# A change to a kernel

A Trainium2 kernel in raw Bass. Each change is traced through the code before it is run; then its result is given, and at the end why.

## The inputs

The reference program's inputs, by name, type and shape:

~~~text
x: float32 [8, 256, 256]
ctx_1024: float32 [8, 256, 256]
mask_BxS2_bf1: bool [8, 256]
mask_BxSxS2_bf1: bool [8, 256, 256]
L0_xattn_Wq: float32 [256, 256]
L0_xattn_Wk: float32 [256, 256]
L0_xattn_Wv: float32 [256, 256]
L0_xattn_Wo: float32 [256, 256]
L0_xattn_bo: float32 [256]
L0_ffn_Wq: float32 [256, 256]
L0_ffn_bq: float32 [256]
L0_ffn_Wk: float32 [256, 256]
L0_ffn_bk: float32 [256]
L0_ffn_Wv: float32 [256, 256]
L0_ffn_bv: float32 [256]
L0_ffn_Wo: float32 [256, 256]
L0_ffn_bo: float32 [256]
L0_ffn_router_w: float32 [256, 1]
L0_ffn_router_b: float32 [1]
L0_ffn_W1: float32 [4, 256, 1024]
L0_ffn_b1: float32 [4, 1024]
L0_ffn_W2: float32 [4, 1024, 256]
L0_ffn_b2: float32 [4, 256]
L0_ffn_ln1_g: float32 [256]
L0_ffn_ln1_b: float32 [256]
L0_ffn_ln2_g: float32 [256]
L0_ffn_ln2_b: float32 [256]
~~~

## The kernel

This version passes the check below. Parts that the changes do not touch are left out, as marked.

~~~python
import numpy as np
import concourse.bass as bass
from concourse import mybir
from contextlib import ExitStack
F32 = mybir.dt.float32
BF16 = mybir.dt.bfloat16
U8 = mybir.dt.uint8
I32 = mybir.dt.int32
ALU = mybir.AluOpType
ACT = mybir.ActivationFunctionType
AX = mybir.AxisListType
P = 128
BATCH, SEQ, E = 8, 256, 256
HEADS, HD = 16, 16
DFF, EXPERTS = 1024, 4
TT = SEQ // P
KC = E // P
GROUPS, GH = 4, 4
TERMS = 6
SHIFT_ROW = TERMS * HD
# ... lines 21 to 24 left out
SCALE = float(HD) ** -0.5
EPS = 1e-5
# ... lines 27 to 33 stand in the diff
VECS = ("bo0", "bv1", "bo1", "ln1g", "ln1b", "ln2g", "ln2b", "rw", "b2_0", "b2_1", "b2_2", "b2_3")
def build(nc, io):
    ctx = ExitStack()
    with ctx:
        def sb(name, shape, dt=F32):
            return ctx.enter_context(nc.sbuf_tensor(name, shape, dt))
        def sem(name):
            return ctx.enter_context(nc.semaphore(name))
        def dram(name, shape, dt):
            return nc.dram_tensor(name, shape, dt, kind="Internal").ap()
        w_attn = sb("w_attn", [P, 8, KC, E])
        vec = sb("vec", [P, len(VECS), E])
        ident = sb("ident", [P, P])
        ident_bf = sb("ident_bf", [P, P], BF16)
        bias_qk = sb("bias_qk", [P, 2, KC])
        tri_ones = sb("tri_ones", [P, 2, P])
        rb_sb = sb("rb_sb", [P, 1])
        pad_sb = sb("pad_sb", [P, BATCH * TT], U8)
        w1 = sb("w1", [P, EXPERTS, KC, DFF])
        w2 = sb("w2", [P, EXPERTS, MC, E])
# ... lines 54 to 57 left out
        xb = view(0, 2).rearrange("p (s t e) -> p s t e", s=2, t=TT)
        cb = view(2, 2).rearrange("p (s t e) -> p s t e", s=2, t=TT)
        xT = view(4, 2).rearrange("p (s t e) -> p s t e", s=2, t=KC)
        cT = view(6, 2).rearrange("p (s t e) -> p s t e", s=2, t=KC)
        full = view(8, 2).rearrange("p (s t e) -> p s t e", s=2, t=KC)
        rest = view(10, 2).rearrange("p (s t e) -> p s t e", s=2, t=KC)
        parts = view(12, 3).bitcast(BF16).rearrange("p (o r t e) -> p o r t e", o=2, r=3, t=KC)
        mask_u8 = sb("mask_u8", [P, 2, TT, SEQ], U8)
        src_all = sb("src_all", [P, BATCH * TT, E])
        v_all = sb("v_all", [P, BATCH * TT, E])
        bias_all = sb("bias_all", [P, BATCH * TT, SEQ], BF16)
        seen = sb("seen", [P, BATCH * TT])
        nan_all = sb("nan_all", [P, BATCH * TT])
        stack_q = sb("stack_q", [P, 2, HEADS, SEQ], BF16)
# ... lines 72 to 78 stand in the diff
        o_norm = sb("o_norm", [P, TT, E])
        o_t = sb("o_t", [P, KC, SEQ])
        xres = sb("xres", [P, TT, E])
        resid = sb("resid", [P, TT, E])
# ... lines 83 to 87 left out
        keys_b = sb("keys_b", [P, TT])
        keys = sb("keys", [P, BATCH * TT])
# ... lines 90 to 96 left out
        tile_no = sb("tile_no", [P, SORTED])
# ... lines 98 to 100 left out
        bias_q_scaled = sb("bias_q_scaled", [P, KC])
        x2s = sb("x2s", [P, TT, E])
# ... lines 103 to 111 left out
        bank = [ctx.enter_context(nc.psum_tensor(f"bank{i}", [P, 512], F32)) for i in range(8)]
        q_dram = dram("q_parts", [2 * BATCH, 3, HD, HEADS, SEQ], BF16)
        k_dram = dram("k_parts", [2 * BATCH, 3, HD, HEADS, SEQ], BF16)
        x1_dram = dram("x1_keep", [BATCH * SEQ, E], F32)
# ... lines 116 to 121 stand in the diff
        s_xin = [sem(f"x_loaded{s}") for s in range(2)]
        s_cin = [sem(f"ctx_loaded{s}") for s in range(2)]
        s_min = [sem(f"mask_loaded{s}") for s in range(2)]
        s_bias = sem("mask_bias_ready")
        s_nan = sem("nan_ready")
        s_stats, s_aggr, s_rstd, s_ln = sem("stats_done"), sem("aggr_done"), sem("rstd_done"), sem("ln_done")
        s_tx, s_tc = sem("x_transposed"), sem("ctx_transposed")
        s_xT, s_cT = sem("xT_ready"), sem("cT_ready")
        s_proj = {o: sem(f"{o}_projected") for o in "qkv"}
        s_full = {o: sem(f"{o}_full_ready") for o in "qk"}
        s_hi = {o: sem(f"{o}_hi_ready") for o in "qk"}
        s_rest = {o: sem(f"{o}_rest_ready") for o in "qk"}
        s_mid = {o: sem(f"{o}_mid_ready") for o in "qk"}
        s_lo = {o: sem(f"{o}_lo_ready") for o in "qk"}
        s_stored = {o: sem(f"{o}_parts_stored") for o in "qk"}
        s_v = sem("v_ready")
# ... lines 138 to 142 left out
        s_nt = sem("negmax_transposed")
# ... lines 144 to 155 left out
        s_res = sem("resid_ready")
        s_x1 = sem("x1_ready")
        s_x1st = sem("x1_stored")
        s_end = sem("attention_batch_done")
# ... lines 160 to 162 left out
        s_keys = sem("router_keys_ready")
        s_zero, s_filled = sem("zeros_ready"), sem("sorted_x_cleared")
# ... lines 165 to 181 left out
        s_src = sem("src_staged")
        s_y1, s_y2 = sem("ln1_scaled"), sem("x2_ready")
# ... lines 184 to 186 left out
        OPS = {"q": 0, "k": 1}
        V = {n: vec[:, i, :] for i, n in enumerate(VECS)}
        block = ctx.enter_context(nc.Block())
        def tiles(b):
            return slice(b * TT, b * TT + TT) if isinstance(b, int) else bass.ds(b * TT, TT)
# ... lines 192 to 209 stand in the diff
        def _(sp):
            sp.sem_inc(s_row, ONE)
            sp.sem_inc(s_x1st, ONE)
            sp.sem_inc(s_zst, ONE)
# ... lines 214 to 230 stand in the diff
                    sp.wait_ge(s_mid[o], ONE + B + 1)
                    sp.wait_ge(s_lo[o], ONE + B + 1)
                    dst = (q_dram if o == "q" else k_dram)[B]
                    sp.dma_start(dst.rearrange("r (t d) h k -> (d h) r t k", t=KC), parts[:, OPS[o], :, :, :]).then_inc(s_stored[o], 16)
            def load_stack(B, s, half):
                hs = slice(HALF * half, HALF * half + HALF)
                for r, part, n in Q_LOADS:
                    sp.dma_start(stack_q[HD * r:HD * (r + n), s, hs, :],
                                 q_dram[B, part:part + 1, :, hs, :].to_broadcast([n, HD, HALF, SEQ])).then_inc(s_stack[s][half], 16)
                for r, p0, n in K_LOADS:
                    sp.dma_start(stack_k[HD * r:HD * (r + n), s, hs, :],
                                 k_dram[B, p0:p0 + n, :, hs, :].rearrange("r d h k -> (r d) h k")).then_inc(s_stack[s][half], 16)
            def shift_row(U, g, s):
                sp.wait_ge(s_ntc, ONE + U + 1)
                sp.dma_start(stack_q[SHIFT_ROW:SHIFT_ROW + 1, s, GH * g:GH * g + GH, :].rearrange("o h (t k) -> o (h t) k", t=TT),
# ... lines 246 to 302 stand in the diff
                each_unit(sp, unit)
# ... lines 304 to 306 left out
            sp.dma_start(b1_sb, io["b1"].partition_broadcast(P)).then_inc(s_b1in, 16)
# ... lines 308 to 335 left out
            for t in range(TILES):
                sp.wait_ge(s_outr, t + 1)
                sp.dma_start(out_d[t * P:(t + 1) * P, :], src_all[:, t, :]).then_inc(s_out, 16)
            sp.wait_ge(s_out, 16 * TILES)
        @block.tensor
        def _(pe):
            pe.sem_inc(s_nt, ONE)
# ... lines 343 to 350 stand in the diff
                        last = nc.tensor.transpose(dst[:, c * SEQ + t * P:c * SEQ + (t + 1) * P], src[:, t, c * P:(c + 1) * P], ident[:, :])
                return last
            def project_t(dst, w, xt):
                for t in range(KC):
                    for c in range(KC):
                        last = mm(dst[:, t * SEQ:(t + 1) * SEQ], w_attn[:, w, c, t * P:(t + 1) * P], xt[:, c, :],
                                  start=(c == 0), stop=(c == KC - 1))
                return last
            def project(dst, w, xt):
                for t in range(TT):
                    for c in range(KC):
# ... lines 362 to 394 stand in the diff
                    pe.wait_ge(s_stack[s][g // 2], 16 * STACK_LOADS * (r + a * BATCH // 2 + 1))
                if not isinstance(n, int) or n >= 2:
                    pe.wait_ge(s_max, n - 1)
                for t in range(TT):
                    dst = bank[i % 2][:, t * SEQ:(t + 1) * SEQ]
                    last = mm(dst, stack_q[0:SHIFT_ROW, s, h, t * P:(t + 1) * P], stack_k[0:SHIFT_ROW, s, h, :],
                              start=True, stop=(a == 1))
# ... lines 402 to 411 stand in the diff
                    pe.wait_ge(s_row, ONE + 16 * (U + 1))
                pe.wait_ge(s_exp, CREDIT + n - 1)
                for k in range(TT):
                    dst = bank[2 + i % 2][:, k * SEQ:(k + 1) * SEQ]
# ... lines 416 to 441 left out
            def project_out(B, a):
                pe.wait_ge(s_oT, B + 1)
                project(bank[7], 4 * a + 3, o_t).then_inc(s_wo, 1)
            def attention(a):
                def unit(b, g, s, r, first, ahead):
                    B = b + a * BATCH
# ... lines 448 to 456 stand in the diff
                            if not (first and g == 0):
# ... lines 458 to 471 stand in the diff
                turn_out(4 * B + 3)
                turn_normalised(B)
                project_out(B, a)
# ... lines 475 to 487 stand in the diff
            pe.wait_ge(s_oh, 1)
# ... lines 489 to 495 stand in the diff
                pe.wait_ge(s_xg, 16 * (j + 1))
                for c in range(KC):
                    last = nc.tensor.transpose(bank[7][:, c * P:(c + 1) * P], xg[:, c * P:(c + 1) * P], ident[:, :])
                last.then_inc(s_gx, 1)
# ... lines 500 to 514 left out
            def second_layer(j):
                e = expert(j)
                pe.wait_ge(s_yb, ONE + j)
                for m in range(MC):
                    if m % 4 == 0:
                        pe.wait_ge(s_hT, 2 * j + m // 4 + 1)
                    last = mm(bank[5][:, 0:E], hid_t[:, m, :], w2[:, e, m, :], start=(m == 0), stop=(m == MC - 1))
                last.then_inc(s_y, 1)
# ... lines 523 to 530 stand in the diff
            second_layer(SORTED - 1)
        @block.scalar
        def _(act):
            act.sem_inc(s_xT, ONE)
            act.sem_inc(s_cT, ONE)
            act.sem_inc(s_hi["q"], ONE)
            act.sem_inc(s_hi["k"], ONE)
# ... lines 538 to 575 stand in the diff
                nc.scalar.activation(o_raw[:, :], bank[4][:, 0:SEQ], ACT.Copy).then_inc(s_oraw, 1)
            def copy_normalised(B):
                act.wait_ge(s_t2, ONE + B + 1)
                nc.scalar.activation(o_t[:, :, :].rearrange("p t e -> p (t e)"), bank[7][:, :], ACT.Copy).then_inc(s_oT, 1)
            def attention(a):
                def unit(b, g, s, r, first, ahead):
                    B = b + a * BATCH
                    U = 4 * B + g
# ... lines 584 to 591 left out
                each_unit(act, unit)
                B = (a + 1) * BATCH - 1
# ... lines 594 to 601 stand in the diff
                nc.scalar.activation(xg_t, bank[7][:, 0:KC * P].rearrange("p (c t) -> p c t", c=KC), ACT.Copy).then_inc(s_gxT, 1)
            def relu(j):
                for n in range(2):
                    act.wait_ge(s_ht, 2 * j + n + 1)
# ... lines 606 to 613 stand in the diff
            pool.sem_inc(s_rest["q"], ONE)
# ... lines 615 to 623 stand in the diff
                pool.wait_ge(s_ln, ONE + n)
                pool.tensor_tensor(rstd[:, :], var_eps[:, :], neg_half[:, :], ALU.pow).then_inc(s_rstd, 1)
            def split(B):
                for o in "qk":
                    n = OPS[o]
                    pool.wait_ge(s_full[o], B + 1)
                    pool.wait_ge(s_hi[o], ONE + B + 1)
                    pool.wait_ge(s_lo[o], ONE + B)
                    pool.tensor_tensor(rest[:, n, :, :], full[:, n, :, :], parts[:, n, 0, :, :], ALU.subtract).then_inc(s_rest[o], 1)
                for o in "qk":
                    n = OPS[o]
                    pool.wait_ge(s_mid[o], ONE + B + 1)
                    pool.tensor_tensor(parts[:, n, 2, :, :], rest[:, n, :, :], parts[:, n, 1, :, :], ALU.subtract).then_inc(s_lo[o], 1)
            def spread_v(b, g):
# ... lines 638 to 653 stand in the diff
                    spread_v(0, g)
                def residual(b):
                    pool.wait_ge(s_end, ONE + b + a * BATCH)
# ... lines 657 to 664 left out
                    i.then_inc(s_res, 1)
# ... lines 666 to 678 stand in the diff
                with pool.Fori(1, BATCH - 1) as b:
# ... lines 680 to 682 left out
            pool.wait_ge(s_filled, ONE + 16 * SORTED)
# ... lines 684 to 695 left out
        def _(dve):
# ... lines 697 to 699 left out
            dve.sem_inc(s_end, ONE)
            dve.sem_inc(s_ln, ONE)
            dve.sem_inc(s_yb, ONE)
            step = [0]
            def link(ins):
                step[0] += 1
# ... lines 706 to 714 stand in the diff
                i.then_inc(s_stats, 1)
# ... lines 716 to 723 left out
            def norm_apply(n, src, dst, tiles):
                dve.wait_ge(s_rstd, n + 1)
                for t in range(tiles):
                    i = nc.vector.tensor_scalar(dst(t), src(t), mv[:, t, 0:1], rstd[:, t:t + 1], ALU.subtract, ALU.mult)
                i.then_inc(s_ln, 1)
            def layer_norm(n, src, dst, tiles=TT):
                norm_stats(n, src, tiles)
                norm_aggregate(n, tiles)
                norm_apply(n, src, dst, tiles)
            def take_v(a, b):
                B = b + a * BATCH
                dve.wait_ge(s_proj["v"], CREDIT + B + 1)
                for t in range(TT):
                    ps = bank[6][:, t * E:(t + 1) * E]
                    if a:
                        i = nc.vector.tensor_tensor(v_all[:, b * TT + t, :], ps, V["bv1"], ALU.add)
# ... lines 740 to 768 stand in the diff
                dve.wait_ge(s_row, ONE + 16 * U)
                nc.vector.tensor_copy(negmax_t[:, :], bank[5][0:GH * TT, 0:P // 2].bitcast(BF16)).then_inc(s_ntc, 1)
# ... lines 771 to 781 left out
            def add_residual(B, b, a):
                dve.wait_ge(s_wo, B + 1)
                dve.wait_ge(s_res, B + 1)
                for t in range(TT):
                    ps = bank[7][:, t * E:(t + 1) * E]
                    if a == 0:
                        k = b * TT + t
                        k = slice(k, k + 1) if isinstance(b, int) else bass.ds(k, 1)
                        i = nc.vector.scalar_tensor_tensor(resid[:, t, :], ps, nan_all[:, k], resid[:, t, :], ALU.add, ALU.add)
# ... lines 791 to 816 stand in the diff
                    if i == 0:
                        add_residual(B, b, a)
                    if i == 1:
                        dve.wait_ge(s_x1, B + 1)
# ... lines 821 to 859 stand in the diff
            def floor(dst, src, tmp, whole):
# ... lines 861 to 940 left out
def kernel(**inputs):
    import concourse.bacc as bacc
    from concourse.bass_utils import run_bass_kernel_spmd
    I = {k: np.asarray(v) for k, v in inputs.items()}
# ... lines 945 to 947 left out
    w_attn = np.stack([
        by_dim(I[x0 + "Wq"].T), by_dim(I[x0 + "Wk"].T), I[x0 + "Wv"].T, I[x0 + "Wo"].T,
        by_dim(I[f + "Wq"]), by_dim(I[f + "Wk"]), I[f + "Wv"], I[f + "Wo"],
    ])
    vec = np.stack([
        I[x0 + "bo"], I[f + "bv"], I[f + "bo"], I[f + "ln1_g"], I[f + "ln1_b"], I[f + "ln2_g"], I[f + "ln2_b"],
        I[f + "router_w"][:, 0], *I[f + "b2"],
    ])
    bias_qk = np.stack([I[f + n].reshape(HEADS, HD).T.reshape(KC, P) for n in ("bq", "bk")])
# ... lines 957 to 966 left out
        "tile_no": np.arange(SORTED, dtype=np.float32),
# ... lines 968 to 973 left out
    io, given = {}, {}
# ... lines 975 to 977 left out
        io[name] = nc.dram_tensor(f"in_{name}", a.shape, mybir.dt.from_np(a.dtype), kind="ExternalInput").ap()
# ... lines 979 to 982 left out
~~~

## The check

Each version is built for the chip and then run in the instruction-level simulator with its race detector on. The run must end, and the outputs must be finite and agree with the reference within bounds. A version can fail by a data race, a semaphore race, a deadlock, NaN or inf, wrong values, a read of memory that it has not written, or a refusal by the build. The simulator fills memory that was never written with NaN and refuses most reads of bytes that still belong to an earlier tile.

## Change 1, to the kernel above

~~~diff
--- before.py
+++ after.py
@@ -27,7 +27,7 @@
 MASKED = 1e30
 CREDIT = 2
 ONE = 1
-N_CONST = 8
+N_CONST = 7
 MC = DFF // P
 TILES = BATCH * TT
 SORTED = (BATCH * SEQ + EXPERTS * (P - 1)) // P
@@ -72,7 +72,7 @@
         stack_k = sb("stack_k", [P, 2, HEADS, SEQ], BF16)
         probs = sb("probs", [P, 2, GH, TT * SEQ])
         v_ones = sb("v_ones", [P, TT, HEADS, 2 * HD])
-        negmax = sb("negmax", [P, GH * TT], BF16)
+        negmax = sb("negmax", [P, 2, GH * TT], BF16)
         negmax_t = sb("negmax_t", [GH * TT, P], BF16)
         o_raw = sb("o_raw", [P, SEQ])
         rden = sb("rden", [P, TT, GH])
@@ -116,6 +116,8 @@
         sorted_x = dram("sorted_x", [SORTED * P, E], F32)
         sorted_z = dram("sorted_z", [SORTED * P, E], F32)
         s_const = sem("constants_loaded")
+        s_ident_in = sem("ident_loaded")
+        s_w0 = [sem(f"first_w_{o}_loaded") for o in "qkv"]
         s_ident = sem("ident_bf_ready")
         s_ones = sem("ones_ready")
         s_wts = sem("ffn_weights_loaded")
@@ -192,18 +194,19 @@
         def rows(b):
             return slice(b * SEQ, b * SEQ + SEQ) if isinstance(b, int) else bass.ds(b * SEQ, SEQ)
         def each_unit(eng, unit):
-            for g in range(3):
+            for g in range(GROUPS):
                 unit(0, g, 0, 0, True, True)
-            with eng.Fori(0, BATCH // 2 - 1) as r:
-                for s in range(2):
-                    b = 2 * r + s
-                    unit(b, 3, s, r, False, True)
-                    for g in range(3):
-                        unit(b + 1, g, 1 - s, r + s, False, True)
-            b = BATCH - 2
-            unit(b, 3, 0, b // 2, False, True)
+            with eng.Fori(0, BATCH // 2 - 1) as p:
+                for odd in (1, 0):
+                    b, r = 2 * p + 2 - odd, p + 1 - odd
+                    for g in range(GROUPS):
+                        unit(b, g, odd, r, False, True)
             for g in range(GROUPS):
-                unit(b + 1, g, 1, b // 2, False, g < 2)
+                unit(BATCH - 1, g, 1, BATCH // 2 - 1, False, g < 2)
+        def one_ahead(b, g, s):
+            return (b, g + 1, s) if g < 3 else (b + 1, 0, 1 - s)
+        def is_last(b, g):
+            return isinstance(b, int) and b == BATCH - 1 and g == GROUPS - 1
         def two_ahead(b, g, s, r):
             return (b, g + 2, s, r) if g < 2 else (b + 1, g - 2, 1 - s, r + s)
         @block.sync
@@ -214,17 +217,11 @@
             sp.sem_inc(s_filled, ONE)
             sp.sem_inc(s_stored["q"], ONE)
             sp.sem_inc(s_stored["k"], ONE)
-            sp.dma_start(w_attn[:, :, :, :], io["w_attn"].rearrange("n (c p) e -> p n c e", p=P)).then_inc(s_const, 16)
-            sp.dma_start(ident[:, :], io["ident"]).then_inc(s_const, 16)
-            sp.dma_start(vec[:, :, :], io["vec"].partition_broadcast(P)).then_inc(s_const, 16)
-            sp.dma_start(bias_qk[:, :, :], io["bias_qk"]).then_inc(s_const, 16)
-            sp.dma_start(tri_ones[:, :, :], io["tri_ones"]).then_inc(s_const, 16)
-            sp.dma_start(tile_no[:, :], io["tile_no"].partition_broadcast(P)).then_inc(s_const, 16)
-            sp.dma_start(rb_sb[:, :], io["rb"].partition_broadcast(P)).then_inc(s_const, 16)
-            sp.dma_start(pad_sb[:, :], io["pad"]).then_inc(s_const, 16)
-            def load_inputs(b, s):
+            def load_x_in(b, s):
                 sp.dma_start(xb[:, s, :, :], x_d[rows(b), :].rearrange("(t p) e -> p t e", p=P)).then_inc(s_xin[s], 16)
+            def load_ctx(b, s):
                 sp.dma_start(cb[:, s, :, :], c_d[rows(b), :].rearrange("(t p) e -> p t e", p=P)).then_inc(s_cin[s], 16)
+            def load_mask(b, s):
                 sp.dma_start(mask_u8[:, s, :, :], m_d[rows(b), :].rearrange("(t p) e -> p t e", p=P)).then_inc(s_min[s], 16)
             def store_parts(B):
                 for o in "qk":
@@ -246,57 +243,76 @@
                              negmax_t[:, :]).then_inc(s_row, 16)
             def load_xres(b):
                 sp.dma_start(xres[:, :, :], x_d[rows(b), :].rearrange("(t p) e -> p t e", p=P)).then_inc(s_xres, 16)
-            for s in range(2):
-                load_inputs(s, s)
-            sp.wait_ge(s_zero, 1)
-            with sp.Fori(0, SORTED) as j:
-                sp.dma_start(sorted_x[bass.ds(j * P, P), :], x2s[:, 0, :]).then_inc(s_filled, 16)
-            with sp.Fori(0, BATCH // 2 - 1) as p:
+            load_x_in(0, 0)
+            sp.dma_start(ident[:, :], io["ident"]).then_inc(s_ident_in, 16)
+            load_x_in(1, 1)
+            load_ctx(0, 0)
+            for n in range(3):
+                sp.dma_start(w_attn[:, n, :, :], io["w_attn"][n].rearrange("(c p) e -> p c e", p=P)).then_inc(s_w0[n], 16)
+            load_mask(0, 0)
+            sp.dma_start(bias_qk[:, :, :], io["bias_qk"]).then_inc(s_const, 16)
+            load_ctx(1, 1)
+            load_mask(1, 1)
+            sp.dma_start(vec[:, :, :], io["vec"].partition_broadcast(P)).then_inc(s_const, 16)
+            sp.dma_start(tri_ones[:, :, :], io["tri_ones"]).then_inc(s_const, 16)
+            sp.dma_start(tile_no[:, :], io["tile_no"].partition_broadcast(P)).then_inc(s_const, 16)
+            sp.dma_start(rb_sb[:, :], io["rb"].partition_broadcast(P)).then_inc(s_const, 16)
+            sp.dma_start(pad_sb[:, :], io["pad"]).then_inc(s_const, 16)
+            sp.dma_start(w_attn[:, 3:, :, :], io["w_attn"][3:].rearrange("n (c p) e -> p n c e", p=P)).then_inc(s_const, 16)
+            def clear_sorted():
+                sp.wait_ge(s_zero, 1)
+                with sp.Fori(0, SORTED) as j:
+                    sp.dma_start(sorted_x[bass.ds(j * P, P), :], x2s[:, 0, :]).then_inc(s_filled, 16)
+            for a in range(2):
+                B0 = a * BATCH
+                if a == 0:
+                    with sp.Fori(0, BATCH // 2 - 1) as p:
+                        for s in range(2):
+                            b = 2 * p + s
+                            sp.wait_ge(s_tx, b + 1)
+                            load_x_in(b + 2, s)
+                            sp.wait_ge(s_tc, b + 1)
+                            load_ctx(b + 2, s)
+                            sp.wait_ge(s_bias, b + 1)
+                            load_mask(b + 2, s)
+                            store_parts(b)
+                    clear_sorted()
+                else:
+                    with sp.Fori(0, BATCH - 2) as b:
+                        store_parts(b + BATCH)
                 for s in range(2):
-                    b = 2 * p + s
-                    store_parts(b)
-                    sp.wait_ge(s_tx, b + 1)
-                    sp.wait_ge(s_tc, b + 1)
-                    sp.wait_ge(s_bias, b + 1)
-                    load_inputs(b + 2, s)
-            for b in (BATCH - 2, BATCH - 1):
-                store_parts(b)
-            for a in range(2):
-                if a == 1:
-                    with sp.Fori(0, BATCH) as b:
-                        store_parts(b + BATCH)
+                    for o in "qk":
+                        sp.wait_ge(s_stored[o], ONE + 16 * (B0 + s + 1))
+                    for half in range(2):
+                        load_stack(B0 + s, s, half)
+                    store_parts(B0 + BATCH - 2 + s)
+                if a == 0:
+                    load_xres(0)
+                else:
                     for o in "qk":
                         sp.wait_ge(s_stored[o], ONE + 16 * 2 * BATCH)
                     sp.wait_ge(s_proj["v"], CREDIT + 2 * BATCH)
-                    sp.dma_start(w1[:, :, :, :], io["w1"].rearrange("n (c p) f -> p n c f", p=P)).then_inc(s_wts, 16)
-                    sp.dma_start(w2[:, :, :, :], io["w2"].rearrange("n (c p) e -> p n c e", p=P)).then_inc(s_wts, 16)
-                B0 = a * BATCH
-                for o in "qk":
-                    sp.wait_ge(s_stored[o], ONE + 16 * (B0 + 2))
-                for s in range(2):
-                    for half in range(2):
-                        load_stack(B0 + s, s, half)
-                if a == 0:
-                    load_xres(0)
-                for g in range(2):
-                    shift_row(4 * B0 + g, g, 0)
+                shift_row(4 * B0, 0, 0)
                 def unit(b, g, s, r, first, ahead):
                     B = b + B0
                     U = 4 * B + g
-                    if ahead:
-                        _, g2, s2, _ = two_ahead(b, g, s, r)
-                        shift_row(U + 2, g2, s2)
-                    if g == 3 and not isinstance(b, int):
-                        for o in "qk":
-                            sp.wait_ge(s_stored[o], ONE + 16 * (B + 3))
-                        load_stack(B + 2, s, 0)
-                    if g == 0 and not isinstance(b, int):
-                        load_stack(B + 1, 1 - s, 1)
-                    if a == 0 and g == 3 and not (isinstance(b, int) and b == BATCH - 1):
-                        sp.wait_ge(s_res, B + 1)
-                        load_xres(b + 1)
-                    if a == 0 and g == 2 and not first:
+                    if not is_last(b, g):
+                        _, g1, s1 = one_ahead(b, g, s)
+                        shift_row(U + 1, g1, s1)
+                    if g < 2 and not isinstance(b, int):
+                        if g == 0:
+                            for o in "qk":
+                                sp.wait_ge(s_stored[o], ONE + 16 * (B + 2))
+                        load_stack(B + 1, 1 - s, g)
+                    if a == 0 and g == 1 and not first:
+                        sp.wait_ge(s_res, B)
+                        load_xres(b)
+                    if a == 0 and g == 3 and not first:
                         store_x1(b - 1)
+                    dst, src = (w2[:, r, 4 * s:4 * s + 4, :], io["w2"][r, 4 * s * P:4 * (s + 1) * P, :].rearrange("(c p) e -> p c e", p=P)) \
+                        if a == 0 else (w1[:, r, s, :], io["w1"][r, s * P:(s + 1) * P, :])
+                    if g == 2:
+                        sp.dma_start(dst, src).then_inc(s_wts, 16)
                 def store_x1(b):
                     sp.wait_ge(s_x1, b + 1)
                     sp.dma_start(x1_dram[rows(b), :].rearrange("(t p) e -> p t e", p=P), resid[:, :, :]).then_inc(s_x1st, 16)
@@ -343,8 +359,7 @@
             pe.sem_inc(s_ot, ONE)
             pe.sem_inc(s_t2, ONE)
             mm = nc.tensor.matmul
-            pe.wait_ge(s_const, 16 * N_CONST)
-            pe.wait_ge(s_ident, 1)
+            pe.wait_ge(s_ident_in, 16)
             def turn(dst, src):
                 for c in range(KC):
                     for t in range(TT):
@@ -362,33 +377,43 @@
                         last = mm(dst[:, t * E:(t + 1) * E], xt[:, c, t * P:(t + 1) * P], w_attn[:, w, c, :],
                                   start=(c == 0), stop=(c == KC - 1))
                 return last
-            def projections(a, p):
-                for s in range(2):
-                    b = 2 * p + s
-                    B = b + a * BATCH
-                    if a == 0:
-                        pe.wait_ge(s_ln, ONE + B + 1)
-                        pe.wait_ge(s_xT, ONE + B)
-                        turn(bank[s], xb[:, s, :, :]).then_inc(s_tx, 1)
-                        pe.wait_ge(s_cin[s], 16 * p + 16)
-                        pe.wait_ge(s_cT, ONE + B)
-                        turn(bank[2 + s], cb[:, s, :, :]).then_inc(s_tc, 1)
-                    else:
-                        pe.wait_ge(s_src, b + 1)
-                        pe.wait_ge(s_xT, ONE + B)
-                        turn(bank[s], xb[:, s, :, :]).then_inc(s_tx, 1)
-                for s in range(2):
-                    B = 2 * p + s + a * BATCH
-                    src = xT if a else cT
-                    pe.wait_ge(s_xT, ONE + B + 1)
-                    pe.wait_ge(s_hi["q"], ONE + B)
-                    project_t(bank[4], 4 * a, xT[:, s, :, :]).then_inc(s_proj["q"], 1)
-                    if a == 0:
-                        pe.wait_ge(s_cT, ONE + B + 1)
-                    pe.wait_ge(s_hi["k"], ONE + B)
-                    project_t(bank[5], 4 * a + 1, src[:, s, :, :]).then_inc(s_proj["k"], 1)
-                    pe.wait_ge(s_v, ONE + B)
-                    project(bank[6], 4 * a + 2, src[:, s, :, :]).then_inc(s_proj["v"], 1)
+            def turn_inputs(a, b, s, p):
+                B = b + a * BATCH
+                if a == 0:
+                    pe.wait_ge(s_ln, ONE + B + 1)
+                else:
+                    pe.wait_ge(s_src, b + 1)
+                pe.wait_ge(s_xT, ONE + B)
+                turn(bank[s], xb[:, s, :, :]).then_inc(s_tx, 1)
+                if a == 0:
+                    pe.wait_ge(s_cin[s], 16 * p + 16)
+                    pe.wait_ge(s_cT, ONE + B)
+                    turn(bank[2 + s], cb[:, s, :, :]).then_inc(s_tc, 1)
+            def project_batch(a, b, s):
+                B = b + a * BATCH
+                src = xT if a else cT
+                pe.wait_ge(s_xT, ONE + B + 1)
+                pe.wait_ge(s_hi["q"], ONE + B)
+                project_t(bank[4], 4 * a, xT[:, s, :, :]).then_inc(s_proj["q"], 1)
+                if a == 0:
+                    pe.wait_ge(s_cT, ONE + B + 1)
+                pe.wait_ge(s_hi["k"], ONE + B)
+                project_t(bank[5], 4 * a + 1, src[:, s, :, :]).then_inc(s_proj["k"], 1)
+                pe.wait_ge(s_v, ONE + B)
+                project(bank[6], 4 * a + 2, src[:, s, :, :]).then_inc(s_proj["v"], 1)
+            def projections(a):
+                turn_inputs(a, 0, 0, 0)
+                if a == 0:
+                    for n in range(3):
+                        pe.wait_ge(s_w0[n], 16)
+                with pe.Fori(0, BATCH // 2 - 1) as p:
+                    for s in range(2):
+                        b = 2 * p + s
+                        turn_inputs(a, b + 1, 1 - s, p + s)
+                        project_batch(a, b, s)
+                turn_inputs(a, BATCH - 1, 1, BATCH // 2 - 1)
+                project_batch(a, BATCH - 2, 0)
+                project_batch(a, BATCH - 1, 1)
             def max_scores(U, g, i, b, s, r, a):
                 h, n = GH * g + i, GH * U + i
                 if i == 0 and g % 2 == 0:
@@ -402,10 +427,10 @@
                     if a == 0:
                         last = mm(dst, ident_bf[:, :], bias_all[:, b * TT + t, :], start=False, stop=True)
                 last.then_inc(s_mm, 1)
-            def turn_max(U):
+            def turn_max(U, g):
                 pe.wait_ge(s_max, GH * (U + 1))
                 pe.wait_ge(s_ntc, ONE + U)
-                nc.tensor.transpose(bank[5][0:GH * TT, 0:P // 2].bitcast(BF16), negmax[:, :], ident_bf[:, :]).then_inc(s_nt, 1)
+                nc.tensor.transpose(bank[5][0:GH * TT, 0:P // 2].bitcast(BF16), negmax[:, g % 2, :], ident_bf[:, :]).then_inc(s_nt, 1)
             def scores(U, g, i, b, s, a):
                 h, n = GH * g + i, GH * U + i
                 if i == 0:
@@ -448,9 +473,11 @@
                     U = 4 * B + g
                     b2, g2, s2, r2 = two_ahead(b, g, s, r)
                     for i in range(GH):
-                        scores(U, g, i, b, s, a)
                         if ahead:
                             max_scores(U + 2, g2, i, b2, s2, r2, a)
+                        scores(U, g, i, b, s, a)
+                        if i == 0 and not is_last(b, g):
+                            turn_max(U + 1, (g + 1) % GROUPS)
                         if i == 1:
                             if g == 1 and not first:
                                 turn_normalised(B - 1)
@@ -458,14 +485,12 @@
                                 values(U - 1, (g - 1) % GROUPS)
                     if g == 1 and not first:
                         project_out(B - 1, a)
-                    if ahead:
-                        turn_max(U + 2)
                     if not (first and g == 0):
                         turn_out(U - 1)
                 for g in range(2):
                     for i in range(GH):
                         max_scores(4 * a * BATCH + g, g, i, 0, 0, 0, a)
-                    turn_max(4 * a * BATCH + g)
+                turn_max(4 * a * BATCH, 0)
                 each_unit(pe, unit)
                 B = (a + 1) * BATCH - 1
                 values(4 * B + 3, 3)
@@ -475,13 +500,14 @@
             for a in range(2):
                 if a == 1:
                     pe.wait_ge(s_end, ONE + BATCH)
-                with pe.Fori(0, BATCH // 2) as p:
-                    projections(a, p)
+                projections(a)
                 pe.wait_ge(s_v, ONE + BATCH * (a + 1))
                 pe.wait_ge(s_hi["q"], ONE + BATCH * (a + 1))
                 pe.wait_ge(s_hi["k"], ONE + BATCH * (a + 1))
                 if a == 0:
                     pe.wait_ge(s_bias, BATCH)
+                    pe.wait_ge(s_const, 16 * N_CONST)
+                    pe.wait_ge(s_ident, 1)
                 attention(a)
             pe.wait_ge(s_end, ONE + 2 * BATCH)
             flat_oh = onehot[:, :, :].rearrange("p e t -> p (e t)")
@@ -489,7 +515,7 @@
             mm(bank[0][:, 0:EXPERTS * TILES], tri_ones[:, 0, :], flat_oh, start=True, stop=True)
             mm(bank[0][:, EXPERTS * TILES:2 * EXPERTS * TILES], tri_ones[:, 1, :], flat_oh, start=True, stop=True).then_inc(s_rank, 1)
             pe.wait_ge(s_eof, 1)
-            pe.wait_ge(s_wts, 32)
+            pe.wait_ge(s_wts, 16 * 2 * BATCH)
             def expert(j):
                 return pe.value_load(expert_of[0:1, bass.ds(j, 1)], min_val=0, max_val=EXPERTS - 1)
             def turn_x(j):
@@ -523,8 +549,8 @@
             turn_x(0)
             first_layer(0)
             with pe.Fori(0, SORTED - 1) as j:
+                turn_x(j + 1)
                 turn_hidden(j)
-                turn_x(j + 1)
                 first_layer(j + 1)
                 second_layer(j)
             turn_hidden(SORTED - 1)
@@ -538,38 +564,49 @@
             act.sem_inc(s_oraw, ONE)
             act.sem_inc(s_mid["q"], ONE)
             act.sem_inc(s_mid["k"], ONE)
-            act.wait_ge(s_const, 16 * N_CONST)
-            act.wait_ge(s_ident, 1)
             act.sem_inc(s_exp, CREDIT)
             act.sem_inc(s_pv, CREDIT)
             act.sem_inc(s_proj["v"], CREDIT)
-            def projections(a, p):
-                for s in range(2):
-                    B = 2 * p + s + a * BATCH
-                    act.wait_ge(s_tx, B + 1)
-                    act.wait_ge(s_proj["v"], CREDIT + B - 1)
-                    nc.scalar.activation(xT[:, s, :, :].rearrange("p t e -> p (t e)"), bank[s][:, :], ACT.Copy).then_inc(s_xT, 1)
-                    if a == 0:
-                        act.wait_ge(s_tc, B + 1)
-                        nc.scalar.activation(cT[:, s, :, :].rearrange("p t e -> p (t e)"), bank[2 + s][:, :], ACT.Copy).then_inc(s_cT, 1)
-                for s in range(2):
-                    B = 2 * p + s + a * BATCH
-                    for o in "qk":
-                        act.wait_ge(s_proj[o], B + 1)
-                        act.wait_ge(s_rest[o], ONE + B)
-                        act.wait_ge(s_stored[o], ONE + 16 * B)
-                        for t in range(KC):
-                            bias = bias_qk[:, OPS[o], t:t + 1] if a else 0.0
-                            if a and o == "q":
-                                bias = bias_q_scaled[:, t:t + 1]
-                            ps = bank[4 + OPS[o]][:, t * SEQ:(t + 1) * SEQ]
-                            f = nc.scalar.activation(full[:, OPS[o], t, :], ps, ACT.Identity, bias=bias, scale=SCALE if o == "q" else 1.0)
-                            hi = nc.scalar.activation(parts[:, OPS[o], 0, t, :], ps, ACT.Identity, bias=bias, scale=SCALE if o == "q" else 1.0)
-                        f.then_inc(s_full[o], 1)
-                        hi.then_inc(s_hi[o], 1)
-                    for o in "qk":
-                        act.wait_ge(s_rest[o], ONE + B + 1)
-                        nc.scalar.activation(parts[:, OPS[o], 1, :, :], rest[:, OPS[o], :, :], ACT.Copy).then_inc(s_mid[o], 1)
+            def copy_inputs(a, b, s):
+                B = b + a * BATCH
+                act.wait_ge(s_tx, B + 1)
+                act.wait_ge(s_proj["v"], CREDIT + B - 1)
+                nc.scalar.activation(xT[:, s, :, :].rearrange("p t e -> p (t e)"), bank[s][:, :], ACT.Copy).then_inc(s_xT, 1)
+                if a == 0:
+                    act.wait_ge(s_tc, B + 1)
+                    nc.scalar.activation(cT[:, s, :, :].rearrange("p t e -> p (t e)"), bank[2 + s][:, :], ACT.Copy).then_inc(s_cT, 1)
+            def first_parts(a, b):
+                B = b + a * BATCH
+                for o in "qk":
+                    act.wait_ge(s_proj[o], B + 1)
+                    act.wait_ge(s_rest[o], ONE + B)
+                    act.wait_ge(s_stored[o], ONE + 16 * B)
+                    for t in range(KC):
+                        bias = bias_qk[:, OPS[o], t:t + 1] if a else 0.0
+                        if a and o == "q":
+                            bias = bias_q_scaled[:, t:t + 1]
+                        ps = bank[4 + OPS[o]][:, t * SEQ:(t + 1) * SEQ]
+                        f = nc.scalar.activation(full[:, OPS[o], t, :], ps, ACT.Identity, bias=bias, scale=SCALE if o == "q" else 1.0)
+                        hi = nc.scalar.activation(parts[:, OPS[o], 0, t, :], ps, ACT.Identity, bias=bias, scale=SCALE if o == "q" else 1.0)
+                    f.then_inc(s_full[o], 1)
+                    hi.then_inc(s_hi[o], 1)
+            def second_parts(a, b):
+                B = b + a * BATCH
+                for o in "qk":
+                    act.wait_ge(s_rest[o], ONE + B + 1)
+                    nc.scalar.activation(parts[:, OPS[o], 1, :, :], rest[:, OPS[o], :, :], ACT.Copy).then_inc(s_mid[o], 1)
+            def projections(a):
+                copy_inputs(a, 0, 0)
+                with act.Fori(0, BATCH // 2 - 1) as p:
+                    for s in range(2):
+                        b = 2 * p + s
+                        copy_inputs(a, b + 1, 1 - s)
+                        first_parts(a, b)
+                        second_parts(a, b)
+                copy_inputs(a, BATCH - 1, 1)
+                for b in (BATCH - 2, BATCH - 1):
+                    first_parts(a, b)
+                    second_parts(a, b)
             def read_out(U):
                 act.wait_ge(s_pv, CREDIT + U + 1)
                 act.wait_ge(s_ot, ONE + U)
@@ -594,8 +631,10 @@
                 read_out(4 * B + 3)
                 copy_normalised(B)
             for a in range(2):
-                with act.Fori(0, BATCH // 2) as p:
-                    projections(a, p)
+                if a == 1:
+                    act.wait_ge(s_const, 16 * N_CONST)
+                    act.wait_ge(s_ident, 1)
+                projections(a)
                 attention(a)
             def copy_x(j):
                 act.wait_ge(s_gx, j + 1)
@@ -606,8 +645,8 @@
                     nc.scalar.activation(hid_t[:, 4 * n:4 * n + 4, :], bank[3 + n][:, :].rearrange("p (m t) -> p m t", m=4), ACT.Relu).then_inc(s_hT, 1)
             copy_x(0)
             with act.Fori(0, SORTED - 1) as j:
+                copy_x(j + 1)
                 relu(j)
-                copy_x(j + 1)
             relu(SORTED - 1)
         @block.gpsimd
         def _(pool):
@@ -615,9 +654,6 @@
             pool.sem_inc(s_rest["k"], ONE)
             pool.sem_inc(s_lo["q"], ONE)
             pool.sem_inc(s_lo["k"], ONE)
-            pool.memset(stack_k[SHIFT_ROW:SHIFT_ROW + 1, :, :, :], 1.0).then_inc(s_ones, 1)
-            pool.wait_ge(s_ones, 1)
-            pool.memset(v_ones[:, :, :, :], 1.0).then_inc(s_ones, 1)
             pool.memset(neg_half[:, :], -0.5).then_inc(s_ones, 1)
             def inverse_root(n):
                 pool.wait_ge(s_vareps, n + 1)
@@ -638,16 +674,24 @@
                 hs = slice(GH * HD * g, GH * HD * (g + 1))
                 pool.tensor_copy(v_ones[:, :, GH * g:GH * g + GH, 0:HD],
                                  v_all[:, tiles(b), hs].rearrange("p t (h d) -> p t h d", h=GH)).then_inc(s_vones, 1)
-            pool.wait_ge(s_const, 16 * N_CONST)
-            pool.wait_ge(s_ones, 3)
+            pool.wait_ge(s_ones, 1)
             for a in range(2):
-                with pool.Fori(0, BATCH // 2) as p:
+                if a == 0:
+                    for b in range(2):
+                        inverse_root(b)
+                    pool.wait_ge(s_rstd, 2)
+                    pool.memset(stack_k[SHIFT_ROW:SHIFT_ROW + 1, :, :, :], 1.0).then_inc(s_ones, 1)
+                    pool.wait_ge(s_ones, 2)
+                    pool.memset(v_ones[:, :, :, :], 1.0).then_inc(s_ones, 1)
+                    pool.wait_ge(s_ones, 3)
+                with pool.Fori(0, BATCH - 2) as b:
+                    split(b + a * BATCH)
                     if a == 0:
-                        for s in range(2):
-                            inverse_root(2 * p + s)
-                    for s in range(2):
-                        split(2 * p + s + a * BATCH)
+                        inverse_root(b + 2)
+                for b in (BATCH - 2, BATCH - 1):
+                    split(b + a * BATCH)
                 pool.wait_ge(s_v, ONE + BATCH * (a + 1))
+                pool.wait_ge(s_const, 16 * N_CONST)
                 for g in range(GROUPS):
                     if a == 1:
                         pool.wait_ge(s_pv, CREDIT + 4 * BATCH)
@@ -666,13 +710,12 @@
                 def batch(b, first, last):
                     B = b + a * BATCH
                     for g in range(GROUPS):
-                        if g == 1 and not first:
+                        if g == 2 and not first:
                             inverse_root(BATCH + B - 1)
-                        if g == 2:
-                            residual(b)
                         if not last:
                             pool.wait_ge(s_pv, CREDIT + 4 * B + g + 1)
                             spread_v(b + 1, g)
+                    residual(b)
                 if a == 1:
                     pool.wait_ge(s_x1st, ONE + 16 * BATCH)
                 batch(0, True, False)
@@ -706,9 +749,7 @@
                 ins.then_inc(s_step, 1)
                 dve.wait_ge(s_step, step[0])
             nc.vector.memset(x2s[:, :, :], 0.0).then_inc(s_zero, 1)
-            dve.wait_ge(s_const, 16 * N_CONST)
-            link(nc.vector.tensor_copy(ident_bf[:, :], ident[:, :]))
-            nc.vector.tensor_scalar(bias_q_scaled[:, :], bias_qk[:, 0, :], SCALE, None, ALU.mult).then_inc(s_ident, 1)
+            dve.wait_ge(s_ident_in, 16)
             def norm_stats(n, src, tiles):
                 for t in range(tiles):
                     i = nc.vector.bn_stats(stats[:, t, :], src(t))
@@ -740,29 +781,38 @@
                     else:
                         i = nc.vector.tensor_copy(v_all[:, b * TT + t, :], ps)
                 i.then_inc(s_v, 1)
-            def projections0(p):
+            def norm_input(b, s, p):
+                dve.wait_ge(s_xin[s], 16 * p + 16)
+                layer_norm(b, lambda t: xb[:, s, t, :], lambda t: xb[:, s, t, :])
+            def take_mask(b, s, p):
+                dve.wait_ge(s_min[s], 16 * p + 16)
+                nc.vector.tensor_reduce(seen[:, tiles(b)], mask_u8[:, s, :, :], AX.X, ALU.max)
+                nc.vector.tensor_scalar(bias_all[:, tiles(b), :], mask_u8[:, s, :, :], MASKED, -MASKED, ALU.mult, ALU.add).then_inc(s_bias, 1)
+            for b in range(2):
+                norm_input(b, b, 0)
+            link(nc.vector.tensor_copy(ident_bf[:, :], ident[:, :]))
+            with dve.Fori(0, BATCH // 2 - 1) as p:
                 for s in range(2):
                     b = 2 * p + s
-                    dve.wait_ge(s_xin[s], 16 * p + 16)
-                    layer_norm(b, lambda t: xb[:, s, t, :], lambda t: xb[:, s, t, :])
-                for s in range(2):
-                    b = 2 * p + s
-                    dve.wait_ge(s_min[s], 16 * p + 16)
-                    nc.vector.tensor_reduce(seen[:, tiles(b)], mask_u8[:, s, :, :], AX.X, ALU.max)
-                    nc.vector.tensor_scalar(bias_all[:, tiles(b), :], mask_u8[:, s, :, :], MASKED, -MASKED, ALU.mult, ALU.add).then_inc(s_bias, 1)
+                    take_mask(b, s, p)
                     take_v(0, b)
-            with dve.Fori(0, BATCH // 2) as p:
-                projections0(p)
+                    norm_input(b + 2, s, p + 1)
+            for s in range(2):
+                b = BATCH - 2 + s
+                take_mask(b, s, BATCH // 2 - 1)
+                take_v(0, b)
+            dve.wait_ge(s_const, 16 * N_CONST)
+            nc.vector.tensor_scalar(bias_q_scaled[:, :], bias_qk[:, 0, :], SCALE, None, ALU.mult).then_inc(s_ident, 1)
             dve.wait_ge(s_bias, BATCH)
             link(nc.vector.tensor_tensor(seen[:, :], seen[:, :], pad_sb[:, :], ALU.mult))
             link(nc.vector.reciprocal(nan_all[:, :], seen[:, :]))
             link(nc.vector.tensor_scalar(nan_all[:, :], nan_all[:, :], 0.0, None, ALU.mult))
-            def max_head(U, i):
+            def max_head(U, g, i):
                 n = GH * U + i
                 dve.wait_ge(s_mm, n + 1)
-                if i == 0:
-                    dve.wait_ge(s_nt, ONE + U)
-                nc.vector.tensor_reduce(negmax[:, TT * i:TT * i + TT], bank[i % 2][:, :].rearrange("p (t k) -> p t k", t=TT),
+                if i == 0 and not (isinstance(U, int) and U < 2):
+                    dve.wait_ge(s_nt, ONE + U - 1)
+                nc.vector.tensor_reduce(negmax[:, g % 2, TT * i:TT * i + TT], bank[i % 2][:, :].rearrange("p (t k) -> p t k", t=TT),
                                         AX.X, ALU.max, negate=True).then_inc(s_max, 1)
             def copy_max(U):
                 dve.wait_ge(s_nt, ONE + U + 1)
@@ -791,26 +841,27 @@
                     else:
                         i = nc.vector.tensor_tensor(resid[:, t, :], ps, resid[:, t, :], ALU.add)
                 i.then_inc(s_x1, 1)
-            def end_batch(B, b, a):
-                dve.wait_ge(s_ln, ONE + BATCH + B + 1)
-                if a == 0:
-                    nc.vector.tensor_copy(src_all[:, tiles(b), :], x2s[:, :, :]).then_inc(s_end, 1)
-                    return
-                for t in range(TT):
-                    i = nc.vector.tensor_tensor(x2s[:, t, :], x2s[:, t, :], V["ln1g"], ALU.mult)
-                i.then_inc(s_y1, 1)
-                dve.wait_ge(s_y1, b + 1)
-                for t in range(TT):
-                    i = nc.vector.tensor_tensor(x2s[:, t, :], x2s[:, t, :], V["ln1b"], ALU.add)
-                i.then_inc(s_y2, 1)
-                dve.wait_ge(s_y2, b + 1)
-                nc.vector.tensor_copy(src_all[:, tiles(b), :], x2s[:, :, :])
-                for t in range(TT):
-                    i = nc.vector.tensor_tensor_reduce(resid[:, t, :], x2s[:, t, :], V["rw"], 1.0, 0.0,
-                                                       ALU.mult, ALU.add, keys_b[:, t:t + 1])
-                i.then_inc(s_keys, 1)
-                dve.wait_ge(s_keys, b + 1)
-                nc.vector.tensor_copy(keys[:, tiles(b)], keys_b[:, :]).then_inc(s_end, 1)
+            def end_batch(i, B, b):
+                if i == 0:
+                    dve.wait_ge(s_ln, ONE + BATCH + B + 1)
+                    for t in range(TT):
+                        k = nc.vector.tensor_tensor(x2s[:, t, :], x2s[:, t, :], V["ln1g"], ALU.mult)
+                    k.then_inc(s_y1, 1)
+                if i == 1:
+                    dve.wait_ge(s_y1, b + 1)
+                    for t in range(TT):
+                        k = nc.vector.tensor_tensor(x2s[:, t, :], x2s[:, t, :], V["ln1b"], ALU.add)
+                    k.then_inc(s_y2, 1)
+                if i == 2:
+                    dve.wait_ge(s_y2, b + 1)
+                    nc.vector.tensor_copy(src_all[:, tiles(b), :], x2s[:, :, :])
+                if i == 3:
+                    for t in range(TT):
+                        k = nc.vector.tensor_tensor_reduce(resid[:, t, :], x2s[:, t, :], V["rw"], 1.0, 0.0,
+                                                           ALU.mult, ALU.add, keys_b[:, t:t + 1])
+                    k.then_inc(s_keys, 1)
+                    dve.wait_ge(s_keys, b + 1)
+                    nc.vector.tensor_copy(keys[:, tiles(b)], keys_b[:, :]).then_inc(s_end, 1)
             def attention(a):
                 def end_step(i, B, b):
                     n = BATCH + B
@@ -821,39 +872,52 @@
                         norm_stats(n, lambda t: resid[:, t, :], TT)
                     if i == 2:
                         norm_aggregate(n, TT)
-                    if i == 3:
+                    if i == 3 and a == 1:
                         norm_apply(n, lambda t: resid[:, t, :], lambda t: x2s[:, t, :], TT)
-                        end_batch(B, b, a)
+                    if i == 3 and a == 0:
+                        norm_apply(n, lambda t: resid[:, t, :], lambda t: x2s[:, t, :], TT)
+                        dve.wait_ge(s_ln, ONE + BATCH + B + 1)
+                        nc.vector.tensor_copy(src_all[:, tiles(b), :], x2s[:, :, :]).then_inc(s_end, 1)
                 def unit(b, g, s, r, first, ahead):
                     B = b + a * BATCH
                     U = 4 * B + g
                     for i in range(GH):
                         if ahead:
-                            max_head(U + 2, i)
+                            max_head(U + 2, g, i)
+                        if i == 0 and not is_last(b, g):
+                            copy_max(U + 1)
                         if g == 2 and not first:
                             end_step(i, B - 1, b - 1)
-                    if ahead:
-                        copy_max(U + 2)
+                        if a == 1 and g == 3 and not first:
+                            end_batch(i, B - 1, b - 1)
                     if not (first and g == 0):
                         normalise(U - 1, (g - 1) % GROUPS, B - 1 if g == 0 else B)
                 for g in range(2):
                     for i in range(GH):
-                        max_head(4 * a * BATCH + g, i)
-                    copy_max(4 * a * BATCH + g)
+                        max_head(4 * a * BATCH + g, g, i)
+                copy_max(4 * a * BATCH)
                 each_unit(dve, unit)
                 B = (a + 1) * BATCH - 1
                 normalise(4 * B + 3, 3, B)
                 for i in range(4):
                     end_step(i, B, BATCH - 1)
+                if a == 1:
+                    for i in range(4):
+                        end_batch(i, B, BATCH - 1)
             for a in range(2):
                 if a == 1:
-                    with dve.Fori(0, BATCH // 2) as p:
+                    def stage_input(b, s):
+                        dve.wait_ge(s_tx, BATCH + b - 1)
+                        nc.vector.tensor_copy(xb[:, s, :, :], src_all[:, tiles(b), :]).then_inc(s_src, 1)
+                    for b in range(2):
+                        stage_input(b, b)
+                    with dve.Fori(0, BATCH // 2 - 1) as p:
                         for s in range(2):
                             b = 2 * p + s
-                            dve.wait_ge(s_tx, BATCH + b - 1)
-                            nc.vector.tensor_copy(xb[:, s, :, :], src_all[:, tiles(b), :]).then_inc(s_src, 1)
-                        for s in range(2):
-                            take_v(1, 2 * p + s)
+                            take_v(1, b)
+                            stage_input(b + 2, s)
+                    for b in (BATCH - 2, BATCH - 1):
+                        take_v(1, b)
                 if a == 0:
                     dve.wait_ge(s_filled, ONE + 16 * SORTED)
                 attention(a)
~~~

### Trace

Step 1. Hunks in order.
- `N_CONST` goes 8 to 7; `negmax` gains a dimension of 2; new semaphores `s_ident_in`, `s_w0`.
- `each_unit` is regrouped per batch; `one_ahead` and `is_last` are new.
- SP: input loads split, constants reordered, `clear_sorted` moved, the stack loads, `load_xres` and `store_x1` shifted; `w1`/`w2` go in 16 pieces on `s_wts`.
- PE: projections pipelined one batch ahead; `turn_max` one unit ahead instead of two; `s_wts` wait changed; `turn_x(j + 1)` before `turn_hidden(j)`.
- ACT: the matching projection split; `copy_x(j + 1)` before `relu(j)`.
- Pool: memsets moved, `split` per batch, `residual` after the spreads, `inverse_root` at g = 2.
- DVE: norms two ahead, `max_head`/`copy_max` changed, `end_batch` spread over units.

Step 2. Constants. The `s_const` DMAs are now bias_qk, vec, tri_ones, tile_no, rb, pad and `w_attn[:, 3:]`: seven, equal to `N_CONST`. Weights 0 to 2 are awaited through `s_w0` before the first projection. ACT reads `bias_qk` and `bias_q_scaled` only for a = 1, behind its moved wait. PE waits for `s_const` and `s_ident` before attention, covering `w_attn` 3 to 7 and `ident_bf`, whose `link` wait precedes the `s_ident` increment. Pool waits for `s_const` before attention. Counts agree.

Step 3. Is there a cycle in the a = 0 projections? DVE: norm 0, norm 1, mask 0, take_v 0, norm 2, mask 1, take_v 1, norm 3. PE: turn 0, turn 1, project 0, turn 2, project 1. Turn 2 needs norm 2, which follows take_v 0, which needs project 0: already issued. Norm 2 needs x of batch 2, loaded by SP after `s_tx` ≥ 1, and `inverse_root(2)`, which Pool runs after `split(0)`. Split 0 needs ACT's `first_parts(0)`, after copy 1, after turn 1. `first_parts(1)` needs store 0, for which SP needs `s_bias` ≥ 1, from mask 0, before take_v 0. No edge points forward. At the last trip (p = 2, s = 1) norm 7 and `inverse_root(7)` are issued; PE ends with turn 7, project 6, project 7.

Step 4. Are the slots free when refilled? `copy_inputs` for batch 2 overwrites `xT` slot 0 and waits for `s_proj["v"]` ≥ CREDIT + 1, so project 0 is finished, its v matmuls last in PE order. Bank[s] waits for `s_xT` ≥ ONE + B, covering the copy of batch B − 2. `mask_u8` waits for `s_bias`, `cb` for `s_tc`. For a = 1, `stage_input(2)` waits for `s_tx` ≥ 9, so batch 8's turn has read slot 0. These hold.

Step 5. Pool memsets. `stack_k`'s ones row and `v_ones` are now written after two roots. Who orders them before PE? `s_ones` ≥ 3 precedes the first `split`, and its `s_rest`/`s_lo` lead through the stores and stack loads to PE. The chain survives.

Step 6. `negmax` parity. DVE in unit U writes slot g % 2 for U + 2. The last reader of that slot is `turn_max(U)`. The wait inside `max_head(U + 2)` is `ONE + (U + 2) - 1` = U + 2, reached exactly when transposes 0 to U are done. Units 0 and 1 skip it, being first uses. For a = 1 the prologue's 32 waits for transpose 30 and 33 for transpose 31; both happened in the first attention.

Step 7. Does the max chain stall? PE in unit U issues max 0 of U + 2, scores 0 of U, then `turn_max(U + 1)`, needing `s_max` ≥ 4(U + 2): met by DVE's previous unit (or prologue). DVE then runs `copy_max(U + 1)`, whose row wait is ONE + 16(U + 1), the row DMA of U, which scores of U also needed. SP's `shift_row(U + 1)` follows. At U = 30 PE makes transpose 31 and SP row 31; at 31 `is_last` stops all three engines. No cycle.

Step 8. Stack reloads. In batches 1 to 6 SP loads batch b + 1 at g = 0 and 1 into slot 1 − s, last read by batch b − 1. The preceding `shift_row(U + 1)` waits for `s_ntc`, thus for PE's `turn_max(U + 1)` in unit (b, 0), issued after every score of batch b − 1. The Trainium skill's TensorE page states that matmuls complete in program order, so the slot is free. PE first needs the new half 0 at (b, 2), half 1 at (b + 1, 0). `r`: b = 1 gives slot 0, r = 1; b = 6 gives slot 1, r = 3. Matching counts.

Step 9. Residual chain. At SP (b, 1) `s_res` ≥ B needs `residual(b - 1)`, which needs values of (b − 1, 3), issued in PE unit (b, 0): no later shift row required. `add_residual(b - 1)` runs at DVE (b, 2), after `project_out` in (b, 1). Its `norm_apply` needs Pool's root at g = 2, after pv of (b, 1), issued at i = 1 of PE unit (b, 2), which DVE's i = 3 wait cannot block, its maxima for i = 0 to 3 being already issued. `store_x1(b - 1)` at SP (b, 3) follows. Lines 657 to 664, with Pool's inner waits, are left out.

Step 10. `end_batch` for a = 1. At (b, 3) it reads `x2s`, written by `norm_apply` at (b, 2) and awaited by `s_ln`; the next `norm_apply` write comes at (b + 1, 2). Its scratch write of `resid` at i = 3 precedes `s_end`, for which `residual(b)` waits. The final batch runs all four steps after the loop.

Step 11. Weight pieces. (r, s) at g = 2 runs through (0,0), (0,1), (1,0) … (3,1): eight pieces of each tensor, 16 DMAs, 256 = `16 * 2 * BATCH`. `w2[:, r, 4s:4s+4, :]` takes 512 rows as four chunks; `w1[:, r, s, :]` takes 128. `view` is left out; its 15 units of 512 floats fit the 8192 of `w1`. The `w1` pieces come after `s_stored` and `s_proj["v"]` reach their final counts, so the staging buffers are drained.

Step 12. Expert loop. `copy_x(j + 1)` overwrites `xg_t` after `s_gx`, from transposes issued after `first_layer(j)`'s matmuls. `relu(j)` follows `turn_hidden(j)`, still after `second_layer(j - 1)`. ACT and PE swap the same pair, so their order agrees.

Step 13. PSUM bank 5. `turn_max` waits for `s_ntc`, so the earlier DVE read is over. Does `turn_out` share that bank? Lines 416 to 441 are left out; no printed line places it there.

Step 14. No fault was found. The riskiest access is the early reload of the stack slot, closed by `shift_row`'s `s_ntc` wait standing before `load_stack`. Remaining doubt lies in hidden PSUM placements. The forecast is a pass.

Verdict before the run: it passes the check (chance of passing: 82 in 100).

### Result

The version passed the check.

## Why change 1 passed

A near version failed with a data race:

~~~text
RaceCondition: Serialization hazard (Pool instruction with Q7 core 6 writing SBUF partitions 96-111 then Pool instruction with Q7 core 0 writing SBUF partitions 96-111): the earlier instruction is Pool instruction #8 and engine Pool is only synchronized with Pool instructions through #7 when the current instruction issues; two Q7 cores both reading, or both writing, the same 16 SBUF partitions at the same time can corrupt data and hang the Pool engine (seen on trn2 hardware). Make the Pool engine wait for the earlier instruction's completion before it issues the current one.
Earlier instruction:
[cut]
~~~

From that version to this one:

~~~diff
--- before.py
+++ after.py
@@ -680,4 +680,5 @@
                     for b in range(2):
                         inverse_root(b)
+                    pool.wait_ge(s_rstd, 2)
                     pool.memset(stack_k[SHIFT_ROW:SHIFT_ROW + 1, :, :, :], 1.0).then_inc(s_ones, 1)
                     pool.wait_ge(s_ones, 2)
@@ -791,6 +792,4 @@
                 norm_input(b, b, 0)
             link(nc.vector.tensor_copy(ident_bf[:, :], ident[:, :]))
-            dve.wait_ge(s_const, 16 * N_CONST)
-            nc.vector.tensor_scalar(bias_q_scaled[:, :], bias_qk[:, 0, :], SCALE, None, ALU.mult).then_inc(s_ident, 1)
             with dve.Fori(0, BATCH // 2 - 1) as p:
                 for s in range(2):
@@ -803,4 +802,6 @@
                 take_mask(b, s, BATCH // 2 - 1)
                 take_v(0, b)
+            dve.wait_ge(s_const, 16 * N_CONST)
+            nc.vector.tensor_scalar(bias_q_scaled[:, :], bias_qk[:, 0, :], SCALE, None, ALU.mult).then_inc(s_ident, 1)
             dve.wait_ge(s_bias, BATCH)
             link(nc.vector.tensor_tensor(seen[:, :], seen[:, :], pad_sb[:, :], ALU.mult))
~~~

The fragile place is on Pool, where change 1 moves the `stack_k` memset behind two roots. `inverse_root(1)` ends in a `pow` writing `rstd[:, :]` on 128 partitions from 0, so Q7 core 6 writes partitions 96-111. `SHIFT_ROW` is 6 * 16 = 96, so the memset of `stack_k[SHIFT_ROW:SHIFT_ROW + 1, ...]` starts at 96 and core 0 serves 96-111.

The Trainium skill's GPSIMD page says consecutive Pool instructions are not a barrier between cores. The deciding rule, two cores writing the same 16 partitions, comes from the message.

`pool.wait_ge(s_rstd, 2)` keeps it right: each `pow` adds one, so both have completed before the memset issues. The near version lacks that line, and its message shows core 6 then core 0 on 96-111. The pair is likely `inverse_root(1)`'s `pow` (instruction #8) and this memset. The first `pow` was already covered: `inverse_root(1)` waits for `s_ln` at `ONE + 1`, which follows norm 0.

The next change of start partition, to `v_ones` at 0, is held by `pool.wait_ge(s_ones, 2)`. Before change 1 the `stack_k` memset came first, with `pool.wait_ge(s_ones, 1)` after it. The later `bias_q_scaled` moves bear on none of this.

The trace in hindsight. The forecast was right. No step's words are false. The gap is in step 5, which handled the moved memsets: it asked only "who orders them before PE?" and followed `s_ones` to the stores. It did not compare the memset at partition 96 with the `pow` before it on Pool, nor mention `pool.wait_ge(s_rstd, 2)`, the line that decides the case. Step 14 accordingly named the stack reload as the riskiest access.

Recounted and sound: seven constants, transposes 30 and 31, 16 weight pieces giving 256.

Steps 9 and 13 left doubts on hidden Pool waits and bank 5, and step 11 rested on the hidden `view`. The pass settles these for the simulator; no chip run is shown.

To carry over. When a Pool memset on a partition slice is moved behind Pool work that starts at another partition, count the Q7 cores from each operand's start partition, and check that Pool waits for the earlier instruction's completion wherever different cores write the same 16 partitions.
